# Input block load split into two halves with their own semaphores, and the last block's x1 copy moved from ScalarE to GpSimd

A Trainium2 kernel in raw Bass, reviewed for correctness before it was run.

## The reference

~~~python
import numpy as np
import jax
import jax.numpy as jnp
def _softmax(x, axis=-1):
    return jax.nn.softmax(x, axis=axis)
def _gelu(x):
    return jax.nn.gelu(x, approximate=True)
def _silu(x):
    return jax.nn.silu(x)
def _sigmoid(x):
    return jax.nn.sigmoid(x)
def _layernorm(x, axis=-1, eps=1e-05):
    m = jnp.mean(x, axis=axis, keepdims=True)
    v = jnp.var(x, axis=axis, keepdims=True)
    return (x - m) / jnp.sqrt(v + eps)
def _scatter_add(tgt, idx, src, axis=0):
    return tgt.at[idx].add(src)
def _segment_sum(src, seg, n):
    return jax.ops.segment_sum(src, seg, n)
kernel_name = 'mk_cond_resid_d2_seqx_r2_710a6b'
def setup_inputs(seed: int=0):
    np.random.seed(seed)
    _w = jnp.asarray
    def _rec_inputs():
        import jax
        import jax.numpy as jnp
        _rk = jax.random.key(seed)
        x = -0.0002919 + 1 * jax.random.normal(jax.random.fold_in(_rk, 1), (8, 512, 512), jnp.float32)
        _lenS = 512 - jax.random.randint(jax.random.fold_in(_rk, 7), (8,), 0, max(1, 512 // 4) + 1, jnp.int32)
        _lenS2 = 512 - jax.random.randint(jax.random.fold_in(_rk, 8), (8,), 0, max(1, 512 // 4) + 1, jnp.int32)
        cond_1024 = 0.0061147 + 1.02565 * jax.random.normal(jax.random.fold_in(_rk, 11), (8, 512), jnp.float32)
        _validS = jnp.arange(512)[None, :] < _lenS[:, None]
        _validS2 = jnp.arange(512)[None, :] < _lenS2[:, None]
        _causal = jnp.tril(jnp.ones((512, 512), dtype=bool))
        mask_Bx1x1xS_ff0 = jnp.where(jnp.ones((8, 1, 1, 512), dtype=bool), 0.0, -1000000000.0).astype(jnp.float32)
        return (x, cond_1024, mask_Bx1x1xS_ff0)
    x, cond_1024, mask_Bx1x1xS_ff0 = _rec_inputs()
    def _L0_cond_setup():
        import jax, jax.numpy as jnp
        import numpy as np
        EMBED = 512
        HEADS = 16
        HDIM = EMBED // HEADS
        MASK_OUT = -10000.0
        def _split_heads(t):
            B, T, _ = t.shape
            return t.reshape(B, T, HEADS, HDIM).transpose(0, 2, 1, 3)
        key = jax.random.key(seed)
        ks = jax.random.split(key, 12)
        B, S = (4, 1023)
        scale = 0.02
        return {'word_hidden_states': jax.random.normal(ks[0], (B, S, EMBED), jnp.float32), 'image_hidden_states': jax.random.normal(ks[1], (B, EMBED), jnp.float32), 'attention_mask': jnp.zeros((B, 1, 1, S), jnp.float32), 'c_attn_w': jax.random.normal(ks[2], (EMBED, 3 * EMBED), jnp.float32) * scale, 'c_attn_b': jnp.zeros((3 * EMBED,), jnp.float32), 'c_proj_w': jax.random.normal(ks[3], (EMBED, EMBED), jnp.float32) * scale, 'c_proj_b': jnp.zeros((EMBED,), jnp.float32), 'uk_w': jax.random.normal(ks[4], (EMBED, EMBED), jnp.float32) * scale, 'uk_b': jnp.zeros((EMBED,), jnp.float32), 'uv_w': jax.random.normal(ks[5], (EMBED, EMBED), jnp.float32) * scale, 'uv_b': jnp.zeros((EMBED,), jnp.float32)}
    _L0_cond_all = _L0_cond_setup()
    _L0_cond_in = {k: v for k, v in _L0_cond_all.items() if k in ('c_attn_w', 'c_attn_b', 'c_proj_w', 'c_proj_b', 'uk_w', 'uk_b', 'uv_w', 'uv_b')}
    del _L0_cond_all
    def _L1_cond_setup():
        import jax, jax.numpy as jnp
        import numpy as np
        N, T, D, H = (64, 256, 512, 512)
        key = jax.random.key(seed)
        k1, k2, k3, k4 = jax.random.split(key, 4)
        x = jax.random.normal(k1, (N, T, D), dtype=jnp.float32)
        h0 = jax.random.normal(k2, (N, H), dtype=jnp.float32)
        Wx = jax.random.normal(k3, (D, H), dtype=jnp.float32) / np.sqrt(D)
        Wh = jax.random.normal(k4, (H, H), dtype=jnp.float32) / np.sqrt(H)
        b = jnp.zeros((H,), dtype=jnp.float32)
        return {'x': x, 'h0': h0, 'Wx': Wx, 'Wh': Wh, 'b': b}
    _L1_cond_all = _L1_cond_setup()
    _L1_cond_in = {k: v for k, v in _L1_cond_all.items() if k in ('Wx', 'Wh', 'b')}
    del _L1_cond_all
    return {'x': x, 'cond_1024': cond_1024, 'mask_Bx1x1xS_ff0': mask_Bx1x1xS_ff0, 'L0_cond_c_attn_w': _L0_cond_in['c_attn_w'], 'L0_cond_c_attn_b': _L0_cond_in['c_attn_b'], 'L0_cond_c_proj_w': _L0_cond_in['c_proj_w'], 'L0_cond_c_proj_b': _L0_cond_in['c_proj_b'], 'L0_cond_uk_w': _L0_cond_in['uk_w'], 'L0_cond_uk_b': _L0_cond_in['uk_b'], 'L0_cond_uv_w': _L0_cond_in['uv_w'], 'L0_cond_uv_b': _L0_cond_in['uv_b'], 'L1_cond_Wx': _L1_cond_in['Wx'], 'L1_cond_Wh': _L1_cond_in['Wh'], 'L1_cond_b': _L1_cond_in['b']}
def reference(x, cond_1024, mask_Bx1x1xS_ff0, L0_cond_c_attn_w, L0_cond_c_attn_b, L0_cond_c_proj_w, L0_cond_c_proj_b, L0_cond_uk_w, L0_cond_uk_b, L0_cond_uv_w, L0_cond_uv_b, L1_cond_Wx, L1_cond_Wh, L1_cond_b):
    import jax
    import jax.numpy as jnp
    def _L0_cond_ref(word_hidden_states, image_hidden_states, attention_mask, c_attn_w, c_attn_b, c_proj_w, c_proj_b, uk_w, uk_b, uv_w, uv_b):
        import jax, jax.numpy as jnp
        import numpy as np
        EMBED = 512
        HEADS = 16
        HDIM = EMBED // HEADS
        MASK_OUT = -10000.0
        def _split_heads(t):
            B, T, _ = t.shape
            return t.reshape(B, T, HEADS, HDIM).transpose(0, 2, 1, 3)
        B, S, _ = word_hidden_states.shape
        qkv = word_hidden_states @ c_attn_w + c_attn_b
        q_word, k_word, v_word = jnp.split(qkv, 3, axis=-1)
        img = image_hidden_states[:, None, :]
        k_img = img @ uk_w.T + uk_b
        v_img = img @ uv_w.T + uv_b
        k = jnp.concatenate([k_img, k_word], axis=1)
        v = jnp.concatenate([v_img, v_word], axis=1)
        q = _split_heads(q_word)
        k = _split_heads(k)
        v = _split_heads(v)
        scores = jnp.einsum('bhqd,bhkd->bhqk', q, k) / jnp.sqrt(jnp.float32(HDIM))
        qi = jnp.arange(S)[:, None]
        kj = jnp.arange(S + 1)[None, :]
        causal = kj <= qi + 1
        scores = jnp.where(causal[None, None], scores, jnp.float32(MASK_OUT))
        zero_col = jnp.zeros(attention_mask.shape[:-1] + (1,), attention_mask.dtype)
        mask = jnp.concatenate([zero_col, attention_mask], axis=-1)
        scores = scores + mask
        attn = jax.nn.softmax(scores, axis=-1)
        out = jnp.einsum('bhqk,bhkd->bhqd', attn, v)
        out = out.transpose(0, 2, 1, 3).reshape(B, S, EMBED)
        out = out @ c_proj_w + c_proj_b
        return out
    def _L1_cond_ref(x, h0, Wx, Wh, b):
        import jax, jax.numpy as jnp
        import numpy as np
        N, T, D, H = (64, 256, 512, 512)
        xw = jnp.einsum('ntd,dh->nth', x, Wx) + b
        def step(prev_h, xw_t):
            next_h = jnp.tanh(prev_h @ Wh + xw_t)
            return (next_h, next_h)
        _, hs = jax.lax.scan(step, h0, jnp.swapaxes(xw, 0, 1))
        return jnp.swapaxes(hs, 0, 1)
    x = x + _L0_cond_ref(x, cond_1024, mask_Bx1x1xS_ff0, L0_cond_c_attn_w, L0_cond_c_attn_b, L0_cond_c_proj_w, L0_cond_c_proj_b, L0_cond_uk_w, L0_cond_uk_b, L0_cond_uv_w, L0_cond_uv_b)
    x = x + _L1_cond_ref(x, cond_1024, L1_cond_Wx, L1_cond_Wh, L1_cond_b)
    return x
_drawn_inputs = setup_inputs
def setup_inputs(seed=0):
    import zlib
    import numpy as np
    out = dict(_drawn_inputs(seed))
    spreads = {'L0_cond_c_attn_b': (0.0, 0.1),
     'L0_cond_c_proj_b': (0.0, 0.1),
     'L0_cond_uk_b': (0.0, 2.0),
     'L0_cond_uv_b': (0.0, 0.8),
     'L1_cond_b': (0.0, 0.1)}
    factors = {'L0_cond_uk_w': 8.0, 'L0_cond_uv_w': 7.353}
    for name, (base, spread) in spreads.items():
        noise = np.random.default_rng([zlib.crc32(name.encode()), seed]).standard_normal(out[name].shape)
        drawn = base * np.exp(spread * noise) if base else spread * noise
        out[name] = jnp.asarray(drawn.astype(out[name].dtype))
    for name, factor in factors.items():
        out[name] = (out[name] * factor).astype(out[name].dtype)
    return out
~~~

## The kernel before

This version passed the check below.

Parts that the change does not touch are left out, as marked.

~~~python
from contextlib import ExitStack
import concourse.bass as bass
from concourse import mybir
P = 128
Q = 32
B = 8
S = 512
D = 512
H = 16
DH = D // H
C = D // P
HC = H // C
BLOCKS = S // P
PAIRS = B // 2
UNITS = 2 * H
STEPS = S // (BLOCKS * PAIRS)
HALF = STEPS // 2
SCALE = DH ** -0.5
ROOT = DH ** 0.5
BANK = 512
KEYLAG = [4, 2, 2, 2]
PVLAG = [6, 4, 4, 4]
HELD_COLUMNS = 4 * S
HELD = [HELD_COLUMNS // (P * (p + 1)) for p in range(BLOCKS)]
TILES = [2 * (P + S) // (P * (p + 2)) for p in range(BLOCKS)]
F32 = mybir.dt.float32
F32R = mybir.dt.float32r
ALU = mybir.AluOpType
ACT = mybir.ActivationFunctionType
LEAD = 16
V_STORES = 32 * PAIRS * (BLOCKS - 1)
KQ_STORES = 16 * 6
WEIGHT_LOADS = 16 * 2
SETUP_LOADS = 16 * 11
WAITS = {("xsplit", 1), ("head", 1), ("head", 18), ("head", 34), ("norm", 1)}
def order(p):
# ... lines 37 to 65 left out
    for kind, i, w in pieces:
        events.append((kind, i))
        done += w
        if p and step < STEPS - 1 and (step < int(STEPS * done / total + 1e-6) or (kind, i) in WAITS):
            steps_until(step + 1)
    if p:
        steps_until(STEPS)
    if p < BLOCKS:
        x1_products = [("wx" if p < BLOCKS - 1 else "keep", c) for c in range(C)]
        x1_rows = [("x1n", e) for e in range(2)]
        events += x1_products + x1_rows if p < BLOCKS - 1 else x1_rows + x1_products
# ... lines 77 to 79 left out
SIDE_JOBS = {"imgturn": "pimgt", "rowturn": "rbc"}
JOBS = ("q", "k", "v", "imgscore", "proj", "wx", "x1n", "out")
# ... lines 82 to 90 left out
def attention_recurrence(nc, x, cond, mask, w_qkv, b_qk, b_v, w_proj, b_proj, uk_w, uk_b, uv_w, uv_b,
                         w_x, w_h, b_h, ident_in, causal_in, headmask_in, out):
    JOB = [jobs(p) for p in range(BLOCKS + 1)]
    base = [0]
    for p in range(BLOCKS):
        base.append(base[-1] + PAIRS * JOB[p]["count"])
    with ExitStack() as ctx:
        def sb(name, shape, dt=F32):
            return ctx.enter_context(nc.sbuf_tensor(name, shape, dt))
        def sem(name):
            return ctx.enter_context(nc.semaphore(name))
# ... lines 102 to 104 left out
        wproj_lo = sb("wproj_lo", [P, C, D], F32R)
        wx = sb("wx", [P, C, D])
        wh = sb("wh", [P, C, D])
        bqk = sb("bqk", [P, 2, C])
# ... lines 109 to 113 left out
        causal = sb("causal", [P, P])
        xin = sb("xin", [P, C, 2 * P])
        xT_hi = sb("xT_hi", [P, C, 2 * P], F32R)
        xT_lo = sb("xT_lo", [P, C, 2 * P], F32R)
# ... lines 118 to 136 left out
        attnT_lo = sb("attnT_lo", [P, C, 2 * P], F32R)
        x1T = sb("x1T", [P, C, 2 * P])
        x1nat = sb("x1nat", [P, 2, D])
        xw = sb("xw", [P, PAIRS, PAIRS, C, 2, STEPS])
        pre = sb("pre", [P, C, Q])
        hist = sb("hist", [P, 2, C, B, HALF])
# ... lines 143 to 145 left out
        dense = [ctx.enter_context(nc.psum_tensor(f"dense{i}", [P, BANK], F32)) for i in range(2)]
        scores = [ctx.enter_context(nc.psum_tensor(f"scores{i}", [P, BANK], F32)) for i in range(2)]
        turned = [ctx.enter_context(nc.psum_tensor(f"turned{i}", [P, BANK], F32)) for i in range(2)]
        pv = ctx.enter_context(nc.psum_tensor("pv", [P, BANK], F32))
        rec = ctx.enter_context(nc.psum_tensor("rec", [P, BANK], F32))
# ... lines 151 to 156 left out
        cond_sb = osb[0:B, :]
        image_w = [wx, wh]
        xw_flat = xw[:].rearrange("p a b c e t -> p (a b c e t)")
        probs_flat = probs_held
        W2 = 3 * D // 2
        raw_qkv = [xw_flat[:, W2 * i:W2 * (i + 1)] for i in range(5)]
        raw_qkv += [probs_flat[:, 0:W2], x1T[:].rearrange("p f t -> p (f t)")[:, 0:W2],
                    msk[:].rearrange("p e n -> p (e n)")[:, 0:W2]]
        raw_proj = [vst[:, c // 2, 2 + c % 2, :] for c in range(C)]
        imgTx = rbc.rearrange("p f (b h) -> p f b h", b=B)
        pre_all = pre[:].rearrange("p f q -> p (f q)")
        x1kept = xw[:].rearrange("p a b f e t -> p a b (f e t)").rearrange(
            "p a b (k f e t) -> p a b k f e t", k=2, f=C, e=2)
        x1step = qT[:].rearrange("p f t -> p (f t)").rearrange("p (k f b t) -> p k f b t", k=2, f=C, b=B)
        kq_dram = nc.dram_tensor("kq_dram", [3, PAIRS, P, C, 2, P + S], F32, kind="Internal").ap()
        v_dram = nc.dram_tensor("v_dram", [B, S, D], F32, kind="Internal").ap()
        vimg_dram = nc.dram_tensor("vimg_dram", [B, H, D], F32, kind="Internal").ap()
        x1_dram = nc.dram_tensor("x1_dram", [B, S, D], F32, kind="Internal").ap()
        weights_loaded = sem("weights_loaded")
        qkv_loaded = [sem(f"qkv_loaded{i}") for i in range(2 * C)]
        proj_loaded = sem("proj_loaded")
        bv_loaded = sem("bv_loaded")
        high_ready = sem("high_ready")
        low_ready = sem("low_ready")
        setup_loaded = sem("setup_loaded")
        setup_turned = sem("setup_turned")
        setup_copied = sem("setup_copied")
        setup_product = sem("setup_product")
        zeroed = sem("zeroed")
        image_ready = sem("image_ready")
        kimg_ready = sem("kimg_ready")
        x_loaded = sem("x_loaded")
        staged = [sem(f"staged{e}") for e in range(2)]
        mask_scaled = sem("mask_scaled")
        mask_ready = sem("mask_ready")
        q_high = sem("q_high")
        k_high = sem("k_high")
        q_whole = sem("q_whole")
        tile_loaded = [sem(f"tile_loaded{i}") for i in range(max(TILES))]
        dense_ready = sem("dense_ready")
        dense_copied = [sem(f"dense_copied{i}") for i in range(2)]
        scores_ready = sem("scores_ready")
        shifted_ready = sem("shifted_ready")
        probs_ready = sem("probs_ready")
        turned_ready = sem("turned_ready")
        turned_copied = [sem(f"turned_copied{i}") for i in range(2)]
        pv_done = sem("pv_done")
        dimg_ready = sem("dimg_ready")
        pimg_ready = sem("pimg_ready")
        total_ready = sem("total_ready")
        recip_ready = sem("recip_ready")
        rinv_ready = sem("rinv_ready")
        attn_summed = sem("attn_summed")
        attn_ready = sem("attn_ready")
        attn_high = sem("attn_high")
        attn_split = sem("attn_split")
        xT_high = sem("xT_high")
        xT_low = sem("xT_low")
        x_used = sem("x_used")
        x1_kept = sem("x1_kept")
        x1_set_out = [sem(f"x1_set_out{i}") for i in range(2)]
        kq_stored = [sem(f"kq_stored{i}") for i in range(2)]
# ... lines 219 to 222 left out
        rec_turned = sem("rec_turned")
        pre_ready = sem("pre_ready")
        h_ready = sem("h_ready")
        out_stored = sem("out_stored")
# ... lines 227 to 233 left out
        def tile_loads(p, r, k):
            before = [sum(PAIRS * (t % TILES[b] == k % TILES[p]) for b in range(p) for t in range(2 * C))]
            a_trip = sum(t % TILES[p] == k % TILES[p] for t in range(2 * C))
            return r * (a_trip * 3 * 16) + (before[0] + k // TILES[p] + 1) * 3 * 16
        def folded(ap):
            return ap.rearrange("p (j f c) -> p f j c", j=C, f=C)
        def trip(p, r):
            return r + PAIRS * p
        def job(p, r, name, i):
            return r * JOB[p]["count"] + (base[p] + JOB[p][name, i])
        def wait_dense(eng, p, r, name, i):
            eng.wait_ge(dense_ready, job(p, r, name, i) + 1)
        def wait_copied(eng, p, r, name, i):
            n = JOB[p][name, i]
            eng.wait_ge(dense_copied[n % 2], since(r * (JOB[p]["count"] // 2) + (base[p] // 2 + n // 2 + 1)))
        def wait_bank(eng, p, r, name, i):
            n = JOB[p][name, i]
            eng.wait_ge(dense_copied[n % 2], since(r * (JOB[p]["count"] // 2) + (base[p] // 2 + n // 2)))
        def bank(p, name, i):
            return dense[JOB[p][name, i] % 2]
        def copied(p, name, i):
            return dense_copied[JOB[p][name, i] % 2]
        def staged_by(p, r):
            return r * 32 + 32 if p == 0 else r * 48 + (PAIRS * 32 + (p - 1) * PAIRS * 48 + 48)
        def step_count(p, r, s):
            return r * STEPS + ((p - 1) * PAIRS * STEPS + s)
        def rec_bank(p, i):
            return scores[0] if p == BLOCKS and i % 2 == 0 else rec
        def split_product(out, hi, lo, moving_hi, moving_lo, first, last):
            pe = nc.tensor
# ... lines 264 to 266 left out
        def chunk_halves(e):
            return [(slice(None), slice(C // 2 * k, C // 2 * (k + 1)), slice(P * e, P * e + P)) for k in range(2)]
        def since(n):
            return n + LEAD
        def after_vimg(n):
            return n + 16
        def alone(eng):
            eng.nop(nofuse=True)
        block = ctx.enter_context(nc.Block())
        @block.sync
        def _(sp):
            for tile, a in ((ident[:], ident_in), (cond_sb, cond), (ukb[:], uk_b), (headmask, headmask_in),
                            (bv[:], uv_b.rearrange("(a n) -> a n", a=1).broadcast_to([P, D])),
                            (bqk[:], b_qk), (bproj[:], b_proj), (bx[:], b_h), (causal[:], causal_in),
                            (vst[:, 0, :, :], uk_w), (vst[:, 1, :, :], uv_w)):
                sp.dma_start(tile, a).then_inc(setup_loaded, 16)
            for i in range(2 * C):
                f, half = divmod(i, 2)
                sp.dma_start(raw_qkv[i], w_qkv[:, f, W2 * half:W2 * (half + 1)]).then_inc(qkv_loaded[i], 16)
            sp.wait_ge(setup_turned, 2 * C)
            for c in range(C):
                sp.dma_start(raw_proj[c], w_proj[:, c, :]).then_inc(proj_loaded, 16)
            for p in range(BLOCKS):
                with sp.Fori(0, PAIRS) as r:
                    g = trip(p, r)
                    sp.wait_ge(x_used, since(g))
                    alone(sp)
                    sp.dma_start(xin[:], x[bass.ds(g, 1), :, :, :].rearrange("a q c t -> q (a c) t")).then_inc(x_loaded, 16)
                    sp.wait_ge(attn_summed, since(g * 2))
                    alone(sp)
                    if p == 0:
                        sp.wait_ge(low_ready, 2 * C)
                        for stored in (v_stored, x1_stored, out_stored):
                            sp.wait_ge(stored, after_vimg(0))
                    sp.wait_ge(v_stored, after_vimg(g * 32) if p < BLOCKS - 1 else after_vimg(V_STORES))
                    for e in range(2):
                        batch = bass.ds(r * 2 + e, 1)
                        sp.dma_start(msk[:, e, 0:P * (p + 1)], mask[batch, 0, 0, 0:P * (p + 1)]
                                     .broadcast_to([P, P * (p + 1)])).then_inc(staged[e], 16)
                        sp.dma_start(vimg[:, e, :], vimg_dram[batch, :, :]).then_inc(staged[e], 16)
                        if p:
                            sp.dma_start(vst[:, e, 0:p, :], v_dram[batch, 0:P * p, :]
                                         .rearrange("a (n q) d -> a q n d", q=P)).then_inc(staged[e], 16)
                    for k in range(2 * C):
                        e, c = divmod(k, C)
                        if k < 2:
                            for name, parts, at in (("q", (qT_hi, qT_hi, qT_lo), 0),
                                                    ("k", (kT_hi, kT_lo, kT_hi), P * (p + 1))):
                                wait_copied(sp, p, r, name, 2 * k)
                                wait_copied(sp, p, r, name, 2 * k + 1)
                                alone(sp)
                                for part, src in enumerate(parts):
                                    sp.dma_start(kq_dram[part, bass.ds(r, 1), :, 2 * k:2 * k + 2, :, at:at + P]
                                                 .rearrange("a q c e t -> q (a c e) t"),
                                                 src[:, 2 * k:2 * k + 2, :].bitcast(F32)
                                                 .rearrange("p c (e t) -> p (c e) t", e=2)).then_inc(kq_stored[k], 16)
                        if k in (0, 2):
                            sp.wait_ge(kq_stored[k // 2], g * KQ_STORES + KQ_STORES)
                            alone(sp)
                        sp.wait_ge(scores_ready, since(g * UNITS + HC * max(0, k - TILES[p] + 1)))
                        alone(sp)
                        for part in range(3):
                            sp.dma_start(heads_tile(p, k)[Q * part:Q * part + Q].bitcast(F32),
                                         kq_dram[part, bass.ds(r, 1), :, c, e, 0:P + P * (p + 1)]
                                         .rearrange("a (j d) t -> d (a j) t", d=Q)).then_inc(tile_loaded[k % TILES[p]], 16)
        @block.gpsimd
        def _(pool):
            for lead in [*dense_copied, *turned_copied, shifted_ready, turned_ready, pv_done, attn_summed,
                         attn_ready, scores_ready, x_used]:
                pool.sem_inc(lead, LEAD)
            pool.wait_ge(image_ready, 2)
            for rows, stored in ((slice(0, 3 * Q // 2), v_stored), (slice(3 * Q // 2, 3 * Q), x1_stored),
                                 (slice(3 * Q, P), out_stored)):
                pool.dma_start(vimg_dram.rearrange("b h d -> (b h) d")[rows, :], vimg_heads[rows, :]).then_inc(stored, 16)
            pool.dma_start(bv[:], b_v.rearrange("(a n) -> a n", a=1).broadcast_to([P, D])).then_inc(bv_loaded, 16)
            for tile, w in ((wx, w_x), (wh, w_h)):
                pool.dma_start(tile[:], w).then_inc(weights_loaded, 16)
            pool.wait_ge(setup_loaded, SETUP_LOADS)
            def load_x1(p, r, k):
                pool.dma_start(x1out[:], x1_dram[:, bass.ds(r * STEPS + ((p - 1) * P + k * HALF), HALF), :]
                               ).then_inc(x1out_loaded, 16)
            for p in range(BLOCKS + 1):
                if p:
                    pool.wait_ge(x1_stored, after_vimg(p * PAIRS * 32))
                with pool.Fori(0, PAIRS) as r:
                    g = trip(p, r)
                    for kind, i in order(p):
                        if kind == "xsplit" and i == 0:
                            for e in range(2):
                                pool.wait_ge(staged[e], staged_by(p, r))
                                alone(pool)
                                pool.tensor_scalar(msk[:, e, 0:P * (p + 1)], msk[:, e, 0:P * (p + 1)], ROOT, None,
                                                   ALU.mult).then_inc(mask_scaled, 1)
                                pool.wait_ge(mask_scaled, g * 2 + (e + 1))
                                pool.tensor_tensor(msk[:, e, P * p:P * (p + 1)], msk[:, e, P * p:P * (p + 1)],
                                                   causal[:], ALU.add).then_inc(mask_ready, 1)
                        elif kind in ("wx", "keep") and i == 0:
                            wait_copied(pool, p, r, "proj", C - 2)
                            wait_copied(pool, p, r, "proj", C - 1)
                            alone(pool)
                            pool.sem_inc(x_used, 1)
                        elif kind == "k" and i == C // 2:
                            wait_copied(pool, p, r, "q", C - 2)
                            wait_copied(pool, p, r, "q", C - 1)
                            alone(pool)
                            pool.tensor_tensor(qT[:], qT_hi[:].bitcast(F32), qT_lo[:].bitcast(F32), ALU.add).then_inc(q_whole, 1)
                        elif kind == "head" and i == 2 and p < BLOCKS - 1:
                            for e in range(2):
                                wait_copied(pool, p, r, "v", 2 + e)
                            alone(pool)
                            for e in range(2):
                                pool.dma_start(v_dram[bass.ds(r * 2 + e, 1), P * p:P * p + P, :],
                                               vst[:, e, p, :]).then_inc(v_stored, 16)
                        elif kind == "x1n":
                            wait_copied(pool, p, r, "x1n", i)
                            alone(pool)
                            pool.dma_start(x1_dram[bass.ds(r * 2 + i, 1), P * p:P * p + P, :],
                                           x1nat[:, i, :]).then_inc(x1_stored, 16)
                        elif kind == "step" and i == 0:
                            load_x1(p, r, 0)
                        elif kind == "out":
                            wait_copied(pool, p, r, "out", i)
                            alone(pool)
                            pool.dma_start(out[:, bass.ds(r * STEPS + ((p - 1) * P + i * HALF), HALF), :], osb[:]
                                           ).then_inc(out_stored, 16)
                            if i == 0:
                                load_x1(p, r, 1)
            pool.wait_ge(out_stored, after_vimg(16 * 2 * PAIRS * BLOCKS))
            pool.wait_ge(v_stored, after_vimg(V_STORES))
            pool.wait_ge(x1_stored, after_vimg(32 * PAIRS * BLOCKS))
        @block.scalar
        def _(act):
            for i in range(2 * C):
                f, half = divmod(i, 2)
                act.wait_ge(qkv_loaded[i], 16)
                act.copy(wqkv_hi[:, f, W2 * half:W2 * (half + 1)], raw_qkv[i]).then_inc(high_ready, 1)
            act.wait_ge(setup_loaded, SETUP_LOADS)
            act.wait_ge(proj_loaded, 16 * C)
            for c in range(C):
                act.copy(wproj_hi[:, c, :], raw_proj[c]).then_inc(high_ready, 1)
            for p in range(BLOCKS + 1):
                n = P * (p + 1)
                def head(r, u):
                    g = trip(p, r)
                    v = u - KEYLAG[p]
                    if 0 <= v < UNITS and v % 2:
                        act.wait_ge(turned_ready, since(g * UNITS + (v + 1)))
                        act.wait_ge(pv_done, since(g * UNITS + (v - 1)))
                        act.copy(probsT[:, 1, 0:n], turned[1][:, 0:n]).then_inc(turned_copied[1], 1)
                    if u < UNITS:
                        e, h = divmod(u, H)
                        act.wait_ge(shifted_ready, since(g * UNITS + (u + 1)))
                        act.activation(held(p)[:, u % HELD[p], :], held(p)[:, u % HELD[p], :], ACT.Exp, scale=-1.0,
                                       bias=nmax[:, e, h:h + 1], accum_out=rowsum[:, e, h:h + 1]).then_inc(probs_ready, 1)
                with act.Fori(0, PAIRS) as r:
                    g = trip(p, r)
                    for kind, i in order(p):
                        if kind == "xsplit":
                            act.wait_ge(x_loaded, g * 16 + 16)
                            act.copy(xT_hi[:, 2 * i:2 * i + 2, :], xin[:, 2 * i:2 * i + 2, :]).then_inc(xT_high, 1)
                        elif kind == "q":
                            wait_dense(act, p, r, "q", i)
                            act.activation(qT_hi[:, i, :], bank(p, kind, i)[:, 0:2 * P], ACT.Identity,
                                           bias=bqk[:, 0, i:i + 1]).then_inc(q_high, 1)
                        elif kind == "k":
                            wait_dense(act, p, r, "k", i)
                            act.activation(kT_hi[:, i, :], bank(p, kind, i)[:, 0:2 * P], ACT.Identity,
                                           bias=bqk[:, 1, i:i + 1]).then_inc(k_high, 1)
                        elif kind == "head":
                            head(r, i)
                        elif kind == "imgprob":
                            act.wait_ge(dimg_ready, g * 2 + (i + 1))
                            act.activation(pimg[:, i, :], dimg[:, i, :], ACT.Exp).then_inc(pimg_ready, 1)
                        elif kind == "imgturn":
                            wait_dense(act, p, r, "pimgt", i)
                            act.copy(pimgT[:], bank(p, "pimgt", i)[0:H, 0:P]).then_inc(copied(p, "pimgt", i), 1)
                        elif kind == "rowturn":
                            wait_dense(act, p, r, "rbc", i)
                            act.copy(x1nat[:, 1, :], bank(p, "rbc", i)[:, :]
                                     ).then_inc(copied(p, "rbc", i), 1)
                        elif kind == "norm":
                            for stored in kq_stored:
                                act.wait_ge(stored, g * KQ_STORES + KQ_STORES)
                            for k, mine in enumerate(chunk_halves(i)):
                                act.wait_ge(attn_ready, since(g * 4 + (i * 2 + k + 1)))
                                act.copy(attnT_hi[mine], x1T[mine]).then_inc(attn_high, 1)
                        elif kind == "wx":
                            wait_dense(act, p, r, "wx", i)
                            cells = xw[:, bass.ds(r, 1), :, i] if p % 2 == 0 else xw[:, :, bass.ds(r, 1), i]
                            act.activation(cells.rearrange("p a g e t -> p (a g) e t"),
                                           bank(p, kind, i)[:, 0:2 * P].rearrange("p (e g t) -> p g e t", e=2, g=PAIRS),
                                           ACT.Identity, bias=bx[:, i:i + 1]).then_inc(copied(p, kind, i), 1)
                        elif kind == "keep":
                            wait_copied(act, p, r, "proj", i)
                            alone(act)
                            act.copy(x1kept[:, :, bass.ds(r, 1), :, i, :, :].rearrange("p a b k e t -> p (a b) k e t"),
                                     x1T[:, i, :].rearrange("p (e a k t) -> p a k e t", e=2, a=PAIRS, k=2)
                                     ).then_inc(x1_kept, 1)
                        elif kind == "x1n":
                            wait_dense(act, p, r, "x1n", i)
                            act.copy(folded(x1nat[:, i, :]),
                                     bank(p, kind, i)[:, :].rearrange("p (f j c) -> p f j c", f=C, j=C)
                                     ).then_inc(copied(p, kind, i), 1)
                        elif kind == "step":
                            act.wait_ge(pre_ready, step_count(p, r, i) + 1)
                            act.activation(hist[:, i // HALF, :, :, i % HALF], pre[:, :, 0:B], ACT.Tanh).then_inc(h_ready, 1)
        @block.vector
        def _(dve):
            def split_qkv(i):
                f, half = divmod(i, 2)
                part = slice(W2 * half, W2 * (half + 1))
                dve.wait_ge(high_ready, i + 1)
                dve.tensor_tensor(wqkv_lo[:, f, part], raw_qkv[i], wqkv_hi[:, f, part].bitcast(F32), ALU.subtract
                                  ).then_inc(low_ready, 1)
            dve.memset(rec[:], 0.0).then_inc(zeroed, 1)
            dve.memset(kimg[:], 0.0).then_inc(zeroed, 1)
            dve.wait_ge(zeroed, 2)
            for e, banks in ((0, scores + turned), (1, dense + [pv, scores[1]])):
                for f in range(C):
                    dve.wait_ge(setup_turned, e * C + f + 1)
                    dve.tensor_copy(image_w[e][:, f, :], banks[f][:, :]).then_inc(setup_copied, 1)
            dve.wait_ge(setup_turned, 2 * C + 1)
# ... lines 489 to 510 left out
            for p in range(BLOCKS + 1):
                n = P * (p + 1)
                if p == BLOCKS:
                    dve.wait_ge(x1_kept, C * PAIRS)
                elif p:
                    for i in range(2):
                        dve.wait_ge(dense_copied[i], since(base[p] // 2))
                def head(r, u):
                    g = trip(p, r)
                    if u < UNITS:
                        e, h = divmod(u, H)
                        dve.wait_ge(scores_ready, since(g * UNITS + (u + 1)))
                        dve.wait_ge(turned_ready, since(g * UNITS + (u - HELD[p] + 1)))
                        if h == 0:
                            dve.wait_ge(mask_ready, g * 2 + (e + 1))
                        alone(dve)
                        dve.tensor_tensor_reduce(out=held(p)[:, u % HELD[p], :], in0=scores[u % 2][:, 0:n],
                                                 in1=msk[:, e, 0:n], scale=-SCALE, scalar=nimg[:, e, h:h + 1],
                                                 op0=ALU.add, op1=ALU.min, accum_out=nmax[:, e, h:h + 1]
                                                 ).then_inc(shifted_ready, 1)
                    v = u - KEYLAG[p]
                    if 0 <= v < UNITS and v % 2 == 0:
                        dve.wait_ge(turned_ready, since(g * UNITS + (v + 1)))
                        dve.wait_ge(pv_done, since(g * UNITS + (v - 1)))
                        dve.tensor_copy(probsT[:, 0, 0:n], turned[0][:, 0:n]).then_inc(turned_copied[0], 1)
                def set_out(r, half):
                    alone(dve)
                    dve.tensor_copy(x1step[:, half].rearrange("p f b t -> p f (b t)")
                                    .rearrange("p f (g u) -> p g f u", g=PAIRS),
                                    x1kept[:, bass.ds(r, 1), :, half].rearrange("p a g f e t -> p (a g) f (e t)")
                                    ).then_inc(x1_set_out[half], 1)
                with dve.Fori(0, PAIRS) as r:
                    g = trip(p, r)
                    for kind, i in order(p):
                        if kind == "xsplit":
                            dve.wait_ge(xT_high, g * 2 + (i + 1))
                            half = slice(2 * i, 2 * i + 2)
                            dve.tensor_tensor(xT_lo[:, half, :], xin[:, half, :], xT_hi[:, half, :].bitcast(F32), ALU.subtract
                                              ).then_inc(xT_low, 1)
                        if kind in ("q", "k"):
# ... lines 551 to 572 left out
                        elif kind == "imgprob":
                            dve.wait_ge(shifted_ready, since(g * UNITS + (i + 1) * H))
                            dve.tensor_tensor(dimg[:, i, :], nmax[:, i, :], nimg[:, i, :], ALU.subtract
                                              ).then_inc(dimg_ready, 1)
# ... lines 577 to 587 left out
                        elif kind == "norm":
                            dve.wait_ge(attn_summed, since(g * 2 + (i + 1)))
                            wait_copied(dve, p, r, "rbc", i)
                            for k, mine in enumerate(chunk_halves(i)):
                                chunks = mine[1]
                                dve.tensor_tensor(x1T[mine], pv[:, :].rearrange("p (c q) -> p c q", c=C)[:, chunks, :],
                                                  rbc[:, chunks, :], ALU.mult).then_inc(attn_ready, 1)
                            for k, mine in enumerate(chunk_halves(i)):
# ... lines 596 to 598 left out
                        elif kind == "proj":
                            wait_dense(dve, p, r, "proj", i)
                            dve.scalar_tensor_tensor(out=x1T[:, i, :], in0=bank(p, kind, i)[:, 0:2 * P],
                                                     scalar=bproj[:, i:i + 1], in1=xin[:, i, :], op0=ALU.add, op1=ALU.add
                                                     ).then_inc(copied(p, kind, i), 1)
                        elif kind == "step":
# ... lines 605 to 610 left out
                            if p == BLOCKS:
                                dve.tensor_tensor(pre[:, :, 0:B], pre[:, :, 0:B],
                                                  bx[:].unsqueeze(2).broadcast_to([P, C, B]), ALU.add).then_inc(pre_ready, 1)
                                if i == 0:
                                    set_out(r, 1)
                            else:
                                cells = xw[:, :, bass.ds(r, 1), :, :, i] if p % 2 else xw[:, bass.ds(r, 1), :, :, :, i]
                                sums = pre[:, :, 0:B].rearrange("p f (b e) -> p f b e", e=2)
                                dve.tensor_tensor(sums, sums, cells.rearrange("p a g f e -> p f (a g) e"),
                                                  ALU.add).then_inc(pre_ready, 1)
                        elif kind == "out":
                            o = r * 2 + ((p - 1) * PAIRS * 2 + i)
# ... lines 623 to 629 left out
        def _(pe):
# ... lines 631 to 657 left out
            for p in range(BLOCKS + 1):
                n = P * (p + 1)
                def head(r, u):
                    g = trip(p, r)
                    if u < UNITS:
# ... lines 663 to 667 left out
                        if j == 0:
                            pe.wait_ge(tile_loaded[k % TILES[p]], tile_loads(p, r, k))
                        pe.wait_ge(shifted_ready, since(g * UNITS + (u - 1)))
                        pe.matmul(scores[u % 2][:, 0:n], heads_tile(p, k)[0:3 * Q, j, 0:P],
                                  heads_tile(p, k)[0:3 * Q, j, P:P + n], start=True, stop=True
                                  ).then_inc(scores_ready, 1)
                    if KEYLAG[p] <= u < UNITS + KEYLAG[p]:
                        v = u - KEYLAG[p]
                        pe.wait_ge(probs_ready, g * UNITS + (v + 1))
                        pe.wait_ge(turned_copied[v % 2], since(g * H + (v // 2)))
                        for k in range(p + 1):
                            last = pe.transpose(turned[v % 2][:, P * k:P * k + P], held(p)[:, v % HELD[p], P * k:P * k + P], ident[:])
                        last.then_inc(turned_ready, 1)
                    if u >= PVLAG[p]:
                        v = u - PVLAG[p]
                        e, h = divmod(v, H)
                        c, j = divmod(h, HC)
                        pe.wait_ge(turned_copied[v % 2], since(g * H + (v // 2 + 1)))
                        if h == 0:
                            pe.wait_ge(attn_ready, since(g * 4 + e * 2))
                        for k in range(p + 1):
                            last = pe.matmul(pv[Q * j:Q * j + Q, P * c:P * c + P], vst[:, e, k, DH * h:DH * h + DH],
# ... lines 690 to 692 left out
                with pe.Fori(0, PAIRS) as r:
                    g = trip(p, r)
                    for kind, i in order(p):
# ... lines 696 to 752 left out
                        elif kind == "wx":
                            if i == 0:
                                pe.wait_ge(weights_loaded, WEIGHT_LOADS)
                                wait_copied(pe, p, r, "proj", C - 2)
                                wait_copied(pe, p, r, "proj", C - 1)
                            for f in range(C):
                                last = pe.matmul(d[:, 0:2 * P], wx[:, f, P * i:P * i + P], x1T[:, f, :],
                                                 start=f == 0, stop=f == C - 1)
                            last.then_inc(dense_ready, 1)
                        elif kind == "x1n":
                            if i == 0 and p == BLOCKS - 1:
                                wait_copied(pe, p, r, "proj", C - 2)
                                wait_copied(pe, p, r, "proj", C - 1)
                            for f in range(C):
                                last = pe.transpose(d[:, P * f:P * f + P], x1T[:, f, P * i:P * i + P], ident[:])
                            last.then_inc(dense_ready, 1)
                        elif kind == "step":
                            before = (i - 1) % STEPS
                            d = rec_bank(p, i)
                            if p == BLOCKS:
                                if i % HALF == 0:
                                    pe.wait_ge(x1_set_out[i // HALF], r + 1)
                                pe.wait_ge(rec_turned, step_count(p, r, i) - 1)
                                for f in range(C):
                                    for j in range(C):
                                        pe.matmul(d[Q * j:Q * j + B, 0:P], x1step[:, i // HALF, f, :, i % HALF],
                                                  wx[:, f, :].rearrange("p (a j c) -> p a j c", a=C, j=C)[:, :, j, :],
                                                  start=f == 0, stop=False)
                            pe.wait_ge(h_ready, step_count(p, r, i) + 1)
                            for f in range(C):
                                for j in range(C):
# ... lines 784 to 787 left out
                        elif kind == "out":
                            wait_bank(pe, p, r, "out", i)
                            pe.wait_ge(h_ready, r * STEPS + ((p - 1) * PAIRS * STEPS + (i + 1) * HALF + 1))
                            for f in range(C):
                                last = pe.transpose(bank(p, kind, i)[:, P * f:P * f + P],
                                                    hist[:, i, f, :, :].rearrange("p b s -> p (b s)"), ident[:])
                            last.then_inc(dense_ready, 1)
def kernel(x, cond_1024, mask_Bx1x1xS_ff0, L0_cond_c_attn_w, L0_cond_c_attn_b, L0_cond_c_proj_w,
# ... lines 796 to 829 left out
    aps = {name: nc.dram_tensor(name, a.shape, mybir.dt.from_np(a.dtype), kind="ExternalInput").ap()
           for name, a in arrays.items()}
    out = nc.dram_tensor("out", (B, S, D), F32, kind="ExternalOutput").ap()
# ... lines 833 to 835 left out
~~~

## The change

The load of `xin` is cut into two chunk pairs. Each pair can then be fetched as soon as the projection epilogue has read its part of the buffer, and ScalarE can begin the high/low split on the first half while the second is in flight. `x_loaded` becomes one semaphore per half, and `x_used` is raised once per chunk pair instead of once per trip. The `keep` copies of x1 into the recycled `xw` space go to GpSimd, which takes four copies per trip off ScalarE in the last block.

~~~diff
--- before.py
+++ after.py
@@ -184,9 +184,9 @@
         setup_product = sem("setup_product")
         zeroed = sem("zeroed")
         image_ready = sem("image_ready")
         kimg_ready = sem("kimg_ready")
-        x_loaded = sem("x_loaded")
+        x_loaded = [sem(f"x_loaded{i}") for i in range(2)]
         staged = [sem(f"staged{e}") for e in range(2)]
         mask_scaled = sem("mask_scaled")
         mask_ready = sem("mask_ready")
         q_high = sem("q_high")
@@ -288,11 +288,13 @@
                 sp.dma_start(raw_proj[c], w_proj[:, c, :]).then_inc(proj_loaded, 16)
             for p in range(BLOCKS):
                 with sp.Fori(0, PAIRS) as r:
                     g = trip(p, r)
-                    sp.wait_ge(x_used, since(g))
-                    alone(sp)
-                    sp.dma_start(xin[:], x[bass.ds(g, 1), :, :, :].rearrange("a q c t -> q (a c) t")).then_inc(x_loaded, 16)
+                    for k in range(2):
+                        sp.wait_ge(x_used, since(g * 2 + k))
+                        alone(sp)
+                        sp.dma_start(xin[:, 2 * k:2 * k + 2, :], x[bass.ds(g, 1), :, 2 * k:2 * k + 2, :]
+                                     .rearrange("a q c t -> q (a c) t")).then_inc(x_loaded[k], 16)
                     sp.wait_ge(attn_summed, since(g * 2))
                     alone(sp)
                     if p == 0:
                         sp.wait_ge(low_ready, 2 * C)
@@ -359,13 +361,20 @@
                                                    ALU.mult).then_inc(mask_scaled, 1)
                                 pool.wait_ge(mask_scaled, g * 2 + (e + 1))
                                 pool.tensor_tensor(msk[:, e, P * p:P * (p + 1)], msk[:, e, P * p:P * (p + 1)],
                                                    causal[:], ALU.add).then_inc(mask_ready, 1)
-                        elif kind in ("wx", "keep") and i == 0:
-                            wait_copied(pool, p, r, "proj", C - 2)
-                            wait_copied(pool, p, r, "proj", C - 1)
+                        elif kind == "proj" and i % 2:
+                            wait_copied(pool, p, r, "proj", i - 1)
+                            wait_copied(pool, p, r, "proj", i)
                             alone(pool)
                             pool.sem_inc(x_used, 1)
+                        elif kind == "keep":
+                            if i == 0:
+                                pool.wait_ge(pre_ready, step_count(p, r, STEPS))
+                            alone(pool)
+                            pool.tensor_copy(x1kept[:, :, bass.ds(r, 1), :, i, :, :].rearrange("p a b k e t -> p (a b) k e t"),
+                                             x1T[:, i, :].rearrange("p (e a k t) -> p a k e t", e=2, a=PAIRS, k=2)
+                                             ).then_inc(x1_kept, 1)
                         elif kind == "k" and i == C // 2:
                             wait_copied(pool, p, r, "q", C - 2)
                             wait_copied(pool, p, r, "q", C - 1)
                             alone(pool)
@@ -421,9 +430,9 @@
                 with act.Fori(0, PAIRS) as r:
                     g = trip(p, r)
                     for kind, i in order(p):
                         if kind == "xsplit":
-                            act.wait_ge(x_loaded, g * 16 + 16)
+                            act.wait_ge(x_loaded[i], g * 16 + 16)
                             act.copy(xT_hi[:, 2 * i:2 * i + 2, :], xin[:, 2 * i:2 * i + 2, :]).then_inc(xT_high, 1)
                         elif kind == "q":
                             wait_dense(act, p, r, "q", i)
                             act.activation(qT_hi[:, i, :], bank(p, kind, i)[:, 0:2 * P], ACT.Identity,
@@ -455,14 +464,8 @@
                             cells = xw[:, bass.ds(r, 1), :, i] if p % 2 == 0 else xw[:, :, bass.ds(r, 1), i]
                             act.activation(cells.rearrange("p a g e t -> p (a g) e t"),
                                            bank(p, kind, i)[:, 0:2 * P].rearrange("p (e g t) -> p g e t", e=2, g=PAIRS),
                                            ACT.Identity, bias=bx[:, i:i + 1]).then_inc(copied(p, kind, i), 1)
-                        elif kind == "keep":
-                            wait_copied(act, p, r, "proj", i)
-                            alone(act)
-                            act.copy(x1kept[:, :, bass.ds(r, 1), :, i, :, :].rearrange("p a b k e t -> p (a b) k e t"),
-                                     x1T[:, i, :].rearrange("p (e a k t) -> p a k e t", e=2, a=PAIRS, k=2)
-                                     ).then_inc(x1_kept, 1)
                         elif kind == "x1n":
                             wait_dense(act, p, r, "x1n", i)
                             act.copy(folded(x1nat[:, i, :]),
                                      bank(p, kind, i)[:, :].rearrange("p (f j c) -> p f j c", f=C, j=C)
~~~

## The check

The check is the build for the chip, then a run in the instruction-level simulator with its race detector on. The run must end, and the outputs must be finite and agree with the reference within bounds. The ways it can end:

A. it passes
B. a data race: two accesses to the same memory (SBUF, PSUM or DRAM) that nothing orders, a PSUM bank conflict among them
C. a semaphore race: a wait that different increments can meet, or an increment or clear that is not ordered with a wait and can change what the wait sees
D. deadlock or hang: instructions wait on each other for ever, whether the build finds the cycle, the simulator stops, or the run times out
E. NaN or inf turns up in an output or on the way
F. wrong values: finite, but they differ from the reference by more than the check allows
G. a read of memory that was never written or still holds another tile's data, or an access out of bounds
H. the build refuses the kernel: no space, an operand or instruction that the hardware rules do not allow, or a check of the builder such as low-precision accumulation
I. the chip stops the program with an error

## The review, before the run

**`x_used`, SP against GpSimd.** This place deserves the least trust.

The only visible increments are the lead of `LEAD` = 16 and GpSimd's `pool.sem_inc(x_used, 1)` under `elif kind == "proj" and i % 2`. With C = 4, that branch fires at i = 1 and i = 3, so there are two increments per trip. Before trip g begins, the count is 16 + 2g. The first increment of trip g makes it 16 + 2g + 1.

SP waits with `sp.wait_ge(x_used, since(g * 2 + k))`.
- For k = 0 the threshold is 16 + 2g, which all earlier trips supply. It is stricter than needed, since 16 + 2g − 1 would do.
- For k = 1 the threshold is 16 + 2g + 1, which only the first increment of the same trip can supply.

Half k of the previous trip is released at count 2(g − 1) + k + 1 = 2g + k − 1. The written wait is one higher than that.

**Trace of p = 0, r = 0.**
1. GpSimd's lead brings `x_used` to 16. SP passes k = 0 and issues `xin[:, 0:2, :]`. It then waits for 17 with `xin[:, 2:4, :]` not yet issued.
2. ScalarE does `xsplit` 0, then waits at `act.wait_ge(x_loaded[i], g * 16 + 16)` with i = 1, which only the blocked DMA raises. The q, k and v products need all four chunks of `xT_hi` and `xT_lo`, so no projection can be reached.
3. GpSimd must reach `proj` 1 to raise `x_used`. It stops sooner, at `pool.wait_ge(staged[e], staged_by(p, r))`, because SP issues the mask and `vimg` loads after the x loads.

SP therefore waits for GpSimd, and GpSimd waits for SP.

Could an unseen increment in the omitted lines break the cycle? The old wait `since(g)` matched one increment per trip exactly. A stray extra increment would have let trip 1 overwrite `xin` before the projection of trip 0 had read it. The earlier version passed with the race detector on, so an extra increment is very unlikely.

**`x_loaded[k]`.** Each half has its own semaphore, which rises by 16 per trip. The wait `g * 16 + 16` is exact, and the two DMAs in flight share no count. Safe.

**`xin` reuse.** DVE's `proj` i reads `xin[:, i, :]`. GpSimd waits for the copies of i − 1 and i before its increment, so the first increment frees chunks 0 and 1 and the second frees 2 and 3. The release side is right. The split reads of `xin` come earlier in DVE's own order.

**`keep` writes into `xw`.** `x1kept[:, :, r]` overlays the `xw[:, :, r]` cells that the steps of p = 3, trip r read. `order(3)` places `keep` after every step. GpSimd waits for `pre_ready` at `step_count(p, r, STEPS)`, the same value as ScalarE's last step wait, `step_count(p, r, 31) + 1`. Safe.

**`keep` reads of `x1T`.** GpSimd waited for all four projection copies at the two odd `proj` events, earlier in its own stream. The next writer is DVE's `norm` of the following trip. It comes after DVE's `mask_ready` wait, and GpSimd raises `mask_ready` after the keeps. Safe, given in-order completion on GpSimd.

**`x1_kept` count.** Four keeps over four trips give 16, which matches `dve.wait_ge(x1_kept, C * PAIRS)`.

**Shapes and operands.** The load slices chunks 2k to 2k + 2 on both sides, giving [128, 2, 256]. The keep copy has four free dimensions [4, 2, 2, 16] in fp32, with both operands in SBUF, so GpSimd does not touch PSUM. ScalarE ran the same access patterns before. A builder refusal is a small remaining risk.

**Numerics.** The arithmetic is unchanged: a copy only changes engine.

**What would correct it.** `since(g * 2 + k - 1)` gives 15 and 16 on trip 0, and 17 and 18 on trip 1. Those are the two releases of trip 0.

Chances: A 2%, B 1%, C 1%, D 92%, E 0%, F 0.5%, G 0.5%, H 3%, I 0%.

Forecast: D

## The result

The version deadlocked.

~~~text
DeadlockException: Deadlock detected!
simulate(): machine quiescent with 42 timeline(s) still parked — deadlock:
  core 0 I-1225: parked on SemWait { wait: SyncWait { sync_type: semaphore, id: 122, ant_name: Some("staged0"), wait_mode: sem_ge_reg, wait_value: None, wait_reg: Some("Pool_tmp_1222") }, receive_overhead_ns: 8 }
  core 0 I-13445: parked on DeviceAcquire { device: Engine { engine: Activation, component: WAIT_STAGE }, role: OTHER, parts: DeviceParts { mask: 65535, mode: 0 } }
  core 0 I-13485: parked on DeviceAcquire { device: Engine { engine: DVE, component: WAIT_STAGE }, role: OTHER, parts: DeviceParts { mask: 65535, mode: 0 } }
  core 0 I-1707: parked on SemWait { wait: SyncWait { sync_type: semaphore, id: 121, ant_name: Some("x_loaded1"), wait_mode: sem_ge_reg, wait_value: None, wait_reg: Some("Activation_tmp_1702") }, receive_overhead_ns: 8 }
  core 0 I-3577: parked on SemWait { wait: SyncWait { sync_type: semaphore, id: 153, ant_name: Some("xT_high"), wait_mode: sem_ge_reg, wait_value: None, wait_reg: Some("DVE_tmp_3574") }, receive_overhead_ns: 7 }
  core 0 I-6735: parked on DeviceAcquire { device: Engine { engine: PE, component: WAIT_STAGE }, role: OTHER, parts: DeviceParts { mask: 65535, mode: 0 } }
  core 0 I-6735: parked on SemWait { wait: SyncWait { sync_type: semaphore, id: 154, ant_name: Some("xT_low"), wait_mode: sem_ge_reg, wait_value: None, wait_reg: Some("PE_tmp_6732") }, receive_overhead_ns: 29 }
  core 0 I-6736: parked on DeviceAcquire { device: Engine { engine: PE, component: WAIT_STAGE }, role: OTHER, parts: DeviceParts { mask: 65535, mode: 0 } }
  core 0 I-6737: parked on DeviceAcquire { device: Engine { engine: PE, component: WAIT_STAGE }, role: OTHER, parts: DeviceParts { mask: 65535, mode: 0 } }
  core 0 I-6738: parked on DeviceAcquire { device: Engine { engine: PE, component: WAIT_STAGE }, role: OTHER, parts: DeviceParts { mask: 65535, mode: 0 } }
  core 0 I-6739: parked on DeviceAcquire { device: Engine { engine: PE, component: WAIT_STAGE }, role: OTHER, parts: DeviceParts { mask: 65535, mode: 0 } }
  core 0 I-6740: parked on DeviceAcquire { device: Engine { engine: PE, component: WAIT_STAGE }, role: OTHER, parts: DeviceParts { mask: 65535, mode: 0 } }
  core 0 I-6742: parked on DeviceAcquire { device: Engine { engine: PE, component: WAIT_STAGE }, role: OTHER, parts: DeviceParts { mask: 65535, mode: 0 } }
  core 0 I-6743: parked on DeviceAcquire { device: Engine { engine: PE, component: WAIT_STAGE }, role: OTHER, parts: DeviceParts { mask: 65535, mode: 0 } }
[cut]
~~~

## The repair

A later version passed the same check. Against the failing version:

~~~diff
--- before.py
+++ after.py
@@ -284,19 +284,19 @@
                 f, half = divmod(i, 2)
                 sp.dma_start(raw_qkv[i], w_qkv[:, f, W2 * half:W2 * (half + 1)]).then_inc(qkv_loaded[i], 16)
             sp.wait_ge(setup_turned, 2 * C)
             for c in range(C):
                 sp.dma_start(raw_proj[c], w_proj[:, c, :]).then_inc(proj_loaded, 16)
             for p in range(BLOCKS):
                 with sp.Fori(0, PAIRS) as r:
                     g = trip(p, r)
                     for k in range(2):
-                        sp.wait_ge(x_used, since(g * 2 + k))
+                        sp.wait_ge(x_used, since(g * 2 + (k - 1)))
                         alone(sp)
                         sp.dma_start(xin[:, 2 * k:2 * k + 2, :], x[bass.ds(g, 1), :, 2 * k:2 * k + 2, :]
                                      .rearrange("a q c t -> q (a c) t")).then_inc(x_loaded[k], 16)
                     sp.wait_ge(attn_summed, since(g * 2))
                     alone(sp)
                     if p == 0:
                         sp.wait_ge(low_ready, 2 * C)
                         for stored in (v_stored, x1_stored, out_stored):
                             sp.wait_ge(stored, after_vimg(0))
~~~

## Why

**The fault.** SP waits for a release that only the trip it is loading can give. The line is `sp.wait_ge(x_used, since(g * 2 + k))`. `since` adds `LEAD` = 16. GpSimd raises `x_used` by 16 at the start, and then by 1 under `elif kind == "proj" and i % 2`, which fires at i = 1 and i = 3. At the start of trip g the count is therefore 16 + 2g.

- For k = 0 the threshold is 16 + 2g, which the earlier trips have already supplied.
- For k = 1 the threshold is 16 + 2g + 1. That is the first `proj` increment of trip g itself.

**Order of events, p = 0, r = 0.** In SP's program the k = 1 wait stands before the k = 1 load and before the `staged[e]` loads of the same trip. SP passes k = 0 at 16, issues `xin[:, 0:2, :]`, and then waits for 17.

ScalarE splits half 0 and then waits for the half-1 load. This is the printed wait on "x_loaded1". DVE is parked on "xT_high" and PE on "xT_low", because both depend on the splits. No projection can be computed, so no `proj` copy can release anything.

GpSimd is the only engine shown raising `x_used`. It is stopped even earlier, on "staged0". That is `pool.wait_ge(staged[e], staged_by(p, r))`, whose DMAs SP has not yet reached. SP waits for an increment that stands later in GpSimd's order, and GpSimd waits for a DMA that stands later in SP's order. ScalarE, DVE and PE close a second path between the same two points through the data.

SP's own entry is not in the printed part of the message, which is cut. The message also prints registers, not values, so SP's position and the trip number come from the count above. No trip can pass the k = 1 wait, so trip 0 is where everything stops.

**The repair.** Its one changed line is `since(g * 2 + (k - 1))`. The thresholds become 15 and 16 on trip 0, and 17 and 18 on trip 1. The count 17 is the first `proj` release of trip 0, after DVE's `proj` copies 0 and 1, which read `xin` chunks 0 and 1. The count 18 is the second release, after chunks 2 and 3. Each half now waits for the previous trip's release of that same half.

This cures the fault and does not merely silence the check. The buffer is still protected, and the repaired version passed with the race detector on.

Only the k = 1 threshold caused the deadlock. Lowering the k = 0 threshold lets the first half load earlier in later trips. Keeping k = 0 at `since(g * 2)` and lowering only k = 1 should also end the deadlock (not run).

**What is not at fault.** The repair leaves these as they were:
- the list of two `x_loaded` semaphores and ScalarE's `x_loaded[i]` wait;
- the two increments per trip on GpSimd;
- the move of the `keep` copies to GpSimd.

**Not settled.** The lines left out could in principle touch `x_used`. Both the stop and the one-line cure fit the case in which they do not.

## On a chip

It would hang on a chip too: the waits form a cycle that no increment can break, whatever the timing. This rests on the code's counts, and on the Trainium skill's page "Debugging Trainium Hangs", which names an unsatisfiable set of semaphore waits as a cause of hangs at the kernel level.

## The review in hindsight

The review was right, and it gave the correction that the repair uses. The deciding step was to write the threshold and the supply in real numbers: "For k = 1 the threshold is 16 + 2g + 1, which only the first increment of the same trip can supply." It then followed SP, ScalarE and GpSimd in program order on the first trip, and named the `staged` wait at which GpSimd stops and the `x_loaded` wait at which ScalarE stops. The tool printed both. It judged unseen increments very unlikely from the earlier version's clean run with one increment per trip.

There is one small gap. Under "`xin` reuse" it orders the split reads by "DVE's own order", but ScalarE reads `xin` in `xsplit` as well. That read is covered because DVE waits on `xT_high` before its own split, a step the review did not write down.

## What to carry to other kernels

When one load and one release per trip are split into k pieces, recompute each threshold as the count at which the previous trip releases that same piece (for a single buffer whose releases come in a fixed order, as here from one engine). Then put trip 0 in: check whether, before any release has happened, every piece's threshold is no more than the semaphore's starting count. A threshold that only an increment from the same trip can reach is a deadlock whenever that increment depends on the load being held back.
